# A change to a kernel

A Trainium2 kernel in Tile. Each change is traced through the code before it is run; then its result is given, and at the end why.

## The inputs

From the reference program:

~~~python
kernel_name = 'mk_gnn_preln_d1_gnn_r8_884bc8'
~~~

The reference program's inputs, by name, type and shape:

~~~text
x: float32 [12500, 128]
src: int32 [400000]
dst: int32 [400000]
edge_attr_32: float32 [400000, 32]
edge_weight1: float32 [400000, 1]
node_vec1: float32 [12500, 1]
L0_gnn_w_src: float32 [128, 128]
L0_gnn_b_src: float32 [128]
L0_gnn_w_dst: float32 [128, 128]
L0_gnn_fc_w1: float32 [32, 64]
L0_gnn_fc_b1: float32 [64]
L0_gnn_fc_w2: float32 [64, 64]
L0_gnn_fc_b2: float32 [64]
L0_gnn_fc_w3: float32 [64, 128]
L0_gnn_fc_b3: float32 [128]
L0_gnn_w_sep: float32 [128, 256]
L0_gnn_b_sep: float32 [256]
L0_gnn_alpha_dot: float32 [1, 8, 16]
L0_gnn_w_proj: float32 [128, 128]
L0_gnn_b_proj: float32 [128]
~~~

## The kernel

This version passes the check below. Parts that the changes do not touch are left out, as marked.

~~~python
from contextlib import ExitStack
import numpy as np
import concourse.bass as bass
import concourse.tile as tile
from concourse import mybir
from concourse.bass import ds
from concourse.masks import make_identity
from concourse._compat import with_exitstack
F32 = mybir.dt.float32
BF16 = mybir.dt.bfloat16
I32 = mybir.dt.int32
AF = mybir.ActivationFunctionType
ALU = mybir.AluOpType
AX = mybir.AxisListType
PSUM = bass.MemoryType.PSUM
DRAM = bass.MemoryType.DRAM
P = 128
C = 128
H = 8
RAD = 32
BANK = 512
FC = 64
ROW = C + H
RESTART = -(2.0**126)
SKIP = 2.0**20
LN_EPS = 1e-5
RP = 125
TPI = 125
SORT_T = 25
CH = 4
GRP = 16
T = 128
TS = 4
SEC = T * TS
W = 64
# ... lines 36 to 42 stand in the diff
    x, src, dst = a["x"], a["src"], a["dst"]
    ea, ew = a["edge_attr_32"], a["edge_weight1"]
    N, E = x.shape[0], src.shape[0]
    NB = -(-N // P)
    NT = E // P
    RC = E // RP
    NS = -(-E // SEC)
    NP = NS // 2
    NX = -(-NP // MP) * MP * PR
    assert NT * P == E and RC * RP == E and NT % TPI == 0 and NT % SORT_T == 0
    assert NB <= P and N < SKIP and E % T == 0 and NS % 34 == 0 and NP % 2 == 1
    dram = ctx.enter_context(tc.tile_pool(name="dram", bufs=1, space=DRAM))
    const = ctx.enter_context(tc.tile_pool(name="const", bufs=1))
    t_src = dram.tile([N, C], F32, name="t_src")
    t_dst = dram.tile([N + W, C], F32, name="t_dst")
    agg = dram.tile([N + W, ROW], F32, name="agg")
    xb = dram.tile([N, C], F32, name="xb")
    win = dram.tile([NS * W, ROW], F32, name="win")
    obs_d = dram.tile([2 * NS, ROW], F32, name="obs_d")
    ends_d = dram.tile([1, 2 * NS + 2], I32, name="ends_d")
    max_d = dram.tile([H, 2 * NS], F32, name="max_d")
    sc_d = [dram.tile([MP // 2, P, SEC], F32, name=f"sc_d{i}") for i in range(2)]
    dstp = dram.tile([E + 2, 1], I32, name="dstp")
    same = dram.tile([1, NX + 1], BF16, name="same")
    src_s = dram.tile([E, 1], I32, name="src_s")
    ew_s = dram.tile([E, 1], F32, name="ew_s")
    ea_s = dram.tile([E, RAD], F32, name="ea_s")
    NF = N // P
    tail = N - NF * P
    assert NB == NF + 1
    XG = 14
    groups = [(t, min(t + XG, NF)) for t in range(0, NF, XG)]
    x_v = x[0:NF * P, :].rearrange("(p t) c -> p t c", t=NF)
    xb_v = xb[0:NF * P, :].rearrange("(p t) c -> p t c", t=NF)
    quads = [(t, min(t + 4, NB)) for t in range(0, NB, 4)]
    Q = len(quads)
    def rows(t):
        return P if t < NF else tail
    def blocks(t0, t1):
        return [(P, t0, min(t1, NF))] * (t0 < NF) + [(tail, NF, NB)] * (t1 > NF)
    ident = const.tile([P, P], F32, name="ident")
    make_identity(nc, ident)
    eps = const.tile([P, 1], F32, name="eps")
    nc.vector.memset(eps, LN_EPS)
    ones = const.tile([P, P], F32, name="ones")
    nc.vector.memset(ones, 1.0)
    carry = const.tile([P, 3, 1], F32, name="carry")
    nc.vector.memset(carry, 0.0)
    bad = const.tile([1, 1], I32, name="bad")
    lane = const.tile([P, P], F32, name="lane")
    nc.gpsimd.iota(lane, pattern=[[1, P]], base=0, channel_multiplier=0,
                   allow_small_or_imprecise_dtypes=True)
    part = const.tile([P, 1], F32, name="part")
    nc.gpsimd.iota(part, pattern=[[0, 1]], base=0, channel_multiplier=1,
                   allow_small_or_imprecise_dtypes=True)
    part8 = const.tile([P, 1], F32, name="part8")
    nc.vector.tensor_scalar(part8, part, float(H), None, op0=ALU.mult)
    spread = const.tile([MQ, P], BF16, name="spread")
    below = const.tile([MQ, P], F32, name="below")
    nc.vector.tensor_scalar(below, lane[:MQ, :], part8[:MQ], None, op0=ALU.subtract)
    above = const.tile([MQ, P], F32, name="above")
    nc.vector.tensor_scalar(above, below, 0.0, None, op0=ALU.is_ge)
    nc.vector.scalar_tensor_tensor(spread, below, float(H), above, op0=ALU.is_lt, op1=ALU.mult)
    zc = 5
    assert N % RP == 0 and N // RP % zc == 0
    z = const.tile([RP, zc * ROW], F32, name="z")
    nc.gpsimd.memset(z, 0.0)
    base = const.tile([1, 2, NP], I32, name="base")
    def zero(i):
        av = agg[0:N, :].rearrange("(p t) c -> p (t c)", p=RP)
        nc.sync.dma_start(out=av[:, i * zc * ROW:(i + 1) * zc * ROW], in_=z)
        if i == 0:
            nc.sync.dma_start(out=agg[N:N + W, :], in_=z[:W, 0:ROW])
    NZ = N // RP // zc
    def mark():
        with tc.tile_pool(name="mark", bufs=1) as mp:
            cur = mp.tile([RP, RC], I32, name="cur")
            prev = mp.tile([RP, RC], I32, name="prev")
            nc.sync.dma_start(out=cur, in_=dstp[1:E + 1, :].rearrange("(p c) o -> p (c o)", p=RP))
            nc.sync.dma_start(out=prev, in_=dstp[0:E, :].rearrange("(p c) o -> p (c o)", p=RP))
# ... lines 123 to 126 left out
    with tc.tile_pool(name="node", bufs=2) as np_, tc.tile_pool(name="node1", bufs=1) as n1, \
# ... lines 128 to 191 left out
        assert NB % 2 == 0
# ... lines 193 to 216 left out
        def turn(i):
            t0, t1 = quads[i]
            h = hs.pop(i)
# ... lines 220 to 284 left out
        NE = 2 * NS
        NC = -(-NE // P)
        ids = const.tile([P, NC], I32, name="ids")
        def places():
            to = n1.tile([NC, 2, P], I32, name="to")
            nc.vector.memset(to, -1)
            for j in range(2):
                nc.sync.dma_start(out=to[0:NC - 1, j, :], in_=ends_d[:, 1 + j:1 + j + (NC - 1) * P]
                                  .rearrange("o (g p) -> (o g) p", p=P))
                nc.sync.dma_start(out=to[NC - 1:NC, j, 0:NE - (NC - 1) * P],
                                  in_=ends_d[:, 1 + j + (NC - 1) * P:1 + j + NE])
            on = n1.tile([NC, P], F32, name="on")
            nc.vector.tensor_tensor(on, to[:, 0, :], to[:, 1, :], op=ALU.is_equal)
            nc.vector.scalar_tensor_tensor(on, on, SKIP, to[:, 0, :], op0=ALU.mult, op1=ALU.add)
            pt = nps.tile([P, NC], F32, name="pb", bufs=1)
            nc.tensor.transpose(pt, on, ident[:NC, :NC])
# ... lines 301 to 304 left out
        tgt = const.tile([P, NP], F32, name="tgt")
# ... lines 306 to 381 left out
    def edges(src_r, ew_r, ea_t, key):
# ... lines 383 to 385 left out
        with tc.tile_pool(name=f"idx_{key}", bufs=1) as ip, \
                tc.tile_pool(name=f"ld_{key}", bufs=3) as lp, \
                tc.tile_pool(name=f"gt_{key}", bufs=6) as gp, \
                tc.tile_pool(name=f"sb_{key}", bufs=2) as sp, \
# ... lines 390 to 431 left out
            def front(c):
# ... lines 433 to 435 left out
                gs, gd = gathered.pop(c)
# ... lines 437 to 476 left out
            def scores(c):
                t0, n = chunks[c]
                w = n * P
                mT, al = fronts.pop(c)
# ... lines 481 to 485 left out
                if c:
                    last, lw = states[c - 1][0], chunks[c - 1][1] * P
                    nc.vector.tensor_copy(X[:, 0, 0:1], last[:, 0, lw:lw + 1])
# ... lines 489 to 498 left out
                nc.scalar.activation(ex[:, :, :w], ex[:, :, :w], AF.Exp)
                states[c] = (X, ex, mT)
            def sums(c):
# ... lines 502 to 508 left out
                if c:
                    last, lw = states[c - 1][0], chunks[c - 1][1] * P
                    ini = [last[:, k, lw:lw + 1] for k in (1, 2)]
# ... lines 512 to 539 left out
            NC = len(chunks)
            for g in range(2):
                loads(g)
            for c in range(min(4, NC)):
                gather(c)
            for c0 in range(0, NC + 4, 2):
                for c in (c0, c0 + 1):
                    if c < NC:
                        g, o = divmod(chunks[c][0], GRP)
                        if o == 0 and (g + 2) * GRP < TPI:
                            loads(g + 2)
                    if 4 <= c + 4 < NC:
                        gather(c + 4)
                for c in (c0, c0 + 1):
                    if c < NC:
                        front(c)
                for c in (c0 - 2, c0 - 1):
                    if 0 <= c < NC:
                        scores(c)
                for c in (c0 - 2, c0 - 1):
                    if 0 <= c < NC:
                        sums(c)
                for c in (c0 - 4, c0 - 3):
                    if 0 <= c < NC:
# ... lines 564 to 580 left out
            above = k1.tile([P, P], F32, name="above")
# ... lines 582 to 642 left out
                    at = k2.tile([P, NB], F32, name="at")
# ... lines 644 to 664 left out
    def windows():
# ... lines 666 to 669 left out
        assert tiles(NP - 1, 0) == TS and 0 < tiles(NP - 1, 1) < TS
        with tc.tile_pool(name="ps", bufs=1, space=PSUM) as pp, \
                tc.manual_schedule(), ExitStack() as held, ExitStack() as work:
            lp = held.enter_context(tc.tile_pool(name="ld", bufs=2, side="right"))
            sp = work.enter_context(tc.tile_pool(name="wk2", bufs=2))
# ... lines 675 to 677 left out
            eTs, h1s, h2s, ohT, m3, mr, mTs, als, S_all, sms, Ps, Pem, pvx, ohs, accs, xs, Ms, pms, p3s, rads, rel, locs, made = (
# ... lines 679 to 704 left out
            def prep_turn(u):
                rows = made.pop(u)
# ... lines 707 to 711 left out
            def loc_turn(u):
                o = BANK // 2 + u % 2 * P
                locs[u] = bank[:T, o:o + P]
                nc.tensor.transpose(locs[u], rel.pop(u), ident)
# ... lines 716 to 748 left out
            def split_md(k, i):
# ... lines 750 to 752 left out
                elif i == 1:
                    mr[k] = lp.tile([P, C], F32, name="mr")
                    nc.vector.tensor_sub(mr[k], md.pop(k), m3[k][:, 0, :])
                elif i == 2:
                    nc.scalar.copy(m3[k][:, 1, :], mr[k])
                else:
                    nc.vector.tensor_sub(m3[k][:, 2, :], mr.pop(k), m3[k][:, 1, :])
# ... lines 760 to 769 left out
            def e_T(k):
                ev = e_g.pop(k)
# ... lines 772 to 786 left out
            def mlp2(k):
                p2 = pp.tile([P, 2, BANK], F32, name="p3")
                h1 = h1s.pop(k)
# ... lines 790 to 808 left out
            def radial(k):
                p3 = p3s.pop(k)
                rads[k] = rad = sp.tile([C, PR], F32, name="rad", bufs=1)
                for f in range(2):
                    n = tiles(k, f) * T
                    s = slice(f * SEC, f * SEC + n)
                    nc.vector.scalar_tensor_tensor(rad[:, s], p3[:, f, 0:n], b3, w_g[k][:, s],
                                                   op0=ALU.add, op1=ALU.mult)
            def sources(k, f):
                pms[k, f] = pp.tile([C, SEC], F32, name=f"pm{f}")
                gs = gath.pop((k, f))
                for t in range(tiles(k, f)):
                    nc.tensor.matmul(pms[k, f][:, t * T:(t + 1) * T], gs[:, t, :], ident,
                                     start=(t == 0), stop=False, is_transpose=True, skip_group_check=True)
            def message(k):
                for j in range(3):
                    for f in range(2):
                        s, n = slice(f * W, (f + 1) * W), tiles(k, f) * T
                        nc.tensor.matmul(pms[k, f][:, 0:n], m3[k][s, j, :], ohT[k][s, 0:n],
                                         start=False, stop=(j == 2), skip_group_check=True)
                rad = rads.pop(k)
                mTs[k] = sp.tile([C, PR], F32, name="mT", bufs=LAG + 1)
                for f in range(2):
                    n = tiles(k, f) * T
                    s = slice(f * SEC, f * SEC + n)
                    nc.vector.scalar_tensor_tensor(mTs[k][:, s], pms.pop((k, f))[:, 0:n], b_n, rad[:, s],
                                                   op0=ALU.add, op1=ALU.mult)
            def alphas(k, f):
                pa = pp.tile([C, SEC], F32, name="pa")
                n = tiles(k, f) * T
                nc.tensor.matmul(pa[:, 0:n], w_a, mTs[k][:, f * SEC:f * SEC + n], start=True, stop=True)
                sl = sp.tile([C, SEC], F32, name="sl")
                nc.scalar.activation(sl[:, 0:n], pa[:, 0:n], AF.Silu, bias=b_a, scale=1.0)
                return pa[:, 0:n], sl[:, 0:n]
            def alphas_sum(k, f, pa, sl):
                al = sp.tile([C, SEC], F32, name="al", bufs=6)[:, 0:tiles(k, f) * T]
                nc.vector.scalar_tensor_tensor(al, pa, 0.25, sl, op0=ALU.mult, op1=ALU.add)
                als[2 * k + f] = al
            def scores(k):
                ps = pp.tile([P, SEC], F32, name="m1")
                js = range(4 if has(k) else 2)
                ns = [tiles(k - 1 + j // 2, j % 2) * T for j in js]
                for j in js:
                    nc.tensor.matmul(ps[32 * j:32 * j + 32, 0:ns[j]], w_s, als.pop(2 * k - 2 + j),
                                     start=True, stop=True)
                Sp = sp.tile([P, SEC], F32, name="Sp")
                m, b = k // MP, k % MP // 2
                if m == LAST_M:
                    if b == 0:
                        S_all[m] = sp.tile([P, SEC], F32, name="S")
                        nc.vector.memset(S_all[m], 0.0)
                    for j0 in range(0, len(ns), 2):
                        for n0, n1, j1 in ((0, ns[j0 + 1], j0 + 2), (ns[j0 + 1], ns[j0], j0 + 1)):
                            if n0 < n1:
                                q = slice(32 * j0, 32 * j1)
                                nc.scalar.activation(Sp[q, n0:n1], ps[q, n0:n1], AF.Identity, bias=b_s[q], scale=1.0)
                    for j in js:
                        q = 32 * b + H * j
                        nc.sync.dma_start(out=S_all[m][q:q + H, 0:ns[j]], in_=Sp[32 * j:32 * j + H, 0:ns[j]])
                    return
                nc.scalar.activation(Sp, ps, AF.Identity, bias=b_s, scale=1.0)
                nc.sync.dma_start(out=sc_d[m % 2][b], in_=Sp)
                if b == MP // 2 - 1:
                    S_all[m] = sp.tile([P, SEC], F32, name="S")
                    at = sc_d[m % 2][0]
                    at = bass.AP(at.tensor, at.offset, [[32 * SEC, MQ], [SEC, H], [1, SEC]])
                    nc.sync.dma_start(out=S_all[m], in_=at)
            def load_sm(m):
                sms[m] = sp.tile([MQ, SEC + 1], BF16, name="sm")
                at = same[0:1, m * MQ * SEC:m * MQ * SEC + 1]
                nc.sync.dma_start(out=sms[m], in_=bass.AP(at.tensor, at.offset, [[SEC, MQ], [1, SEC + 1]]))
            def spread_marks(m, o):
                pt = pp.tile([P, SEC], F32, name="m1")
                nc.tensor.matmul(pt, spread, sms[m][:, o:o + SEC], start=True, stop=True)
                return pt
            def softmax_up(m):
                Ms[m] = sp.tile([P, 2, SEC], F32, name="M")
                nc.vector.tensor_tensor_scan(Ms[m][:, 0, :], spread_marks(m, 0), S_all[m], RESTART,
                                             op0=ALU.add, op1=ALU.max)
            def softmax_down(m):
                M = Ms[m]
# ... lines 890 to 899 stand in the diff
                    for e, q0, q1, o in ((0, 0, n, 0), (1, 0, whole, SEC - 1),
                                         (1, whole, n, E - 1 - (NS - 1) * SEC)):
                        if q1 > q0:
                            at = max_d[0:1, (m * MQ + q0) * 2 + e:(m * MQ + q0) * 2 + e + 1]
                            at = bass.AP(at.tensor, at.offset, [[2, q1 - q0], [2 * NS, H], [1, 1]])
                            nc.sync.dma_start(out=at, in_=M[q0 * H:q1 * H, 1, o:o + 1])
            def softmax_T(m, i):
                pt = half[:T, :].rearrange("p (t q) -> p t q", t=TS // 2)
                t0 = i * (TS // 2)
                for t in range(TS // 2):
                    nc.tensor.transpose(pt[:, t, :], Ps[m][:, (t0 + t) * T:(t0 + t + 1) * T], ident)
                if i == 0:
                    Pem[m] = sp.tile([T, TS, MQ, H], F32, name="Pem")
                nc.scalar.copy(Pem[m][:, t0:t0 + TS // 2].rearrange("p t q h -> p t (q h)"), pt)
            def weights(c):
                pvx[c] = sp.tile([T, 2, TS, ROW], F32, name="pvx", bufs=3)
                q = c % MP * 2
                for f in range(2):
                    nc.scalar.copy(pvx[c][:, f, :, C:ROW], Pem[c // MP][:, :, q + f, :])
            def one_hot(c):
                loc = locs[c // 16]
                ohs[c] = sp.tile([T, 8, W], F32, name="oh", bufs=2)
                t0 = c % 16 * 8
                nc.vector.tensor_tensor(
                    ohs[c][:, :, 0:W - 1], lane[:T, 0:W - 1].unsqueeze(1).to_broadcast([T, 8, W - 1]),
                    loc[:, t0:t0 + 8].unsqueeze(2).to_broadcast([T, 8, W - 1]), op=ALU.is_equal)
                nc.vector.tensor_tensor(
                    ohs[c][:, :, W - 1].rearrange("p (f t) -> p f t", f=2),
                    loc[:, t0:t0 + 8].rearrange("p (f t) -> p f t", f=2),
                    far[:T, 2 * c:2 * c + 2].unsqueeze(2).to_broadcast([T, 2, TS]), op=ALU.is_equal)
            def values(c, f):
                V = pp.tile([T, TS, C], F32, name="V") if c < NP - LAG else \
                    pp.tile([T, TS, C], F32, name=f"pm{f}")
                n = tiles(c, f)
                for t in range(n):
                    o = f * SEC + t * T
                    nc.tensor.matmul(V[:, t, :], mTs[c][:, o:o + T], w_v, start=True, stop=True)
                q = c % MP * 2 + f
                nc.vector.tensor_mul(
                    pvx[c][:, f, 0:n, 0:C].rearrange("p t (h k) -> p t h k", h=H),
                    V[:, 0:n, :].rearrange("p t (h k) -> p t h k", h=H),
                    Pem[c // MP][:, 0:n, q, :].unsqueeze(3).to_broadcast([T, n, H, C // H]))
            def sums(c):
                acc = half[:, 0:ROW]
                for t in range(TS):
                    for f in range(2):
                        n = tiles(c, f)
                        if t < n:
                            nc.tensor.matmul(acc[f * W:(f + 1) * W, :], ohs[c][:, f * TS + t, :],
                                             pvx[c][:, f, t, :], start=(t == 0), stop=(t == n - 1),
                                             skip_group_check=True)
                ob = sp.tile([P, ROW], F32, name="ob", bufs=3)
                nc.vector.tensor_add(ob, acc, bare)
                accs[c] = ob
            def store_win(c):
                nc.sync.dma_start(out=win[c * P:(c + 1) * P, :], in_=accs[c])
            def store(c, f):
                at = nc.sync.value_load(base[0:1, f, c:c + 1])
                st = nc.sync.dma_start(out=agg[ds(at, W - 1), :], in_=accs[c][f * W:(f + 1) * W - 1, :])
                if 2 * c + 1 >= (NC - 1) * (P // 2):
                    tc.declare_no_dep(st.ins, group="combined", reason="its rows follow those of the blocks")
            def load_x(i):
                xs[i] = lp.tile([P, 4, C], F32, name="xs", bufs=1)
                for n, t0, t1 in blocks(*quads[i]):
                    o = quads[i][0]
                    nc.sync.dma_start(out=xs[i][:n, t0 - o:t1 - o, :],
                                      in_=x_v[:, t0:t1, :] if n == P else x[NF * P:N, :].unsqueeze(1))
            def add_x(i):
                t = xs.pop(i)
                for n, t0, t1 in blocks(*quads[i]):
                    u = t[:n, t0 - quads[i][0]:t1 - quads[i][0], :]
                    for j in range(t1 - t0):
                        nc.vector.tensor_add(u[:, j, :], u[:, j, :], b_out[:n])
                    nc.sync.dma_start(out=xb_v[:, t0:t1, :] if n == P else xb[NF * P:N, :].unsqueeze(1), in_=u)
            LAST_M = (NP - 1) // MP
            rows_w = win.rearrange("(s w) c -> s w c", w=W)
            nodes, differ, cuts, mxs, ups, des, rrs, tots = ({} for _ in range(8))
            SB = P // 4
            LATE = SB + LAG + 2
            def width(g):
                return min(P, NE - g * P)
            def small():
                return half.rearrange("p (k q) -> p k q", k=2)
            def block_load(g):
                w, e0 = width(g), g * P
                nodes[g] = sp.tile([P, P + 2], I32, name="node", bufs=1)
                nc.sync.dma_start(out=nodes[g][:, 0:w + 2], in_=ends_d[0:1, e0:e0 + w + 2].to_broadcast([P, w + 2]))
                mxs[g] = sp.tile([P, P], F32, name="mx", bufs=2)
                at = max_d[0:1, e0:e0 + 1]
                nc.sync.dma_start(out=mxs[g][:, 0:w], in_=bass.AP(
                    at.tensor, at.offset, [[NE, H], [0, C // H], [1, w]]))
            def block_rows(g):
                q = width(g) // 2
                s = g * (P // 2)
                rrs[g] = sp.tile([P, ROW], F32, name="rr", bufs=1)
                for i in range(2):
# ... lines 996 to 1002 stand in the diff
                ups[g] = sp.tile([P, P + 1], F32, name="up", bufs=2)
                if g:
                    nc.vector.tensor_copy(ups[g][:, 0:1], ups[g - 1][:, P:P + 1])
                else:
                    nc.vector.memset(ups[g][:, 0:1], 0.0)
                nc.vector.tensor_tensor_scan(ups[g][:, 1:1 + w], cuts[g][:, 0:w], mxs[g][:, 0:w],
                                             ups[g][:, 0:1] if g else RESTART, op0=ALU.add, op1=ALU.max)
            def block_factors(g):
                w, up, mx = width(g), ups[g], mxs[g][:, 0:width(g)]
                de = des[g] = sp.tile([P, P], F32, name="de", bufs=2)[:, 0:w]
# ... lines 1013 to 1021 stand in the diff
                nc.scalar.copy(rx[:w].rearrange("p (h k) -> p h k", h=H),
                               rr[:w, C:ROW].unsqueeze(2).to_broadcast([w, H, C // H]))
                pt = small()
# ... lines 1025 to 1030 stand in the diff
                                         pt[:, k, 0:w].rearrange("p (i s) -> p i s", i=2),
                                         mx[:, 0:w].rearrange("p (s i) -> p i s", i=2))
            def block_totals(g):
                w, de = width(g), des.pop(g)
                for k, r in enumerate(tots[g]):
                    nc.vector.tensor_tensor_scan(r[:, 0:w], de, r[:, 0:w],
                                                 tots[g - 1][k][:, P - 1:P] if g else 0.0, op0=ALU.mult, op1=ALU.add)
            def block_rows_out(g, ob):
                w = width(g)
                po = small().rearrange("p k q -> p (k q)")
                nc.tensor.transpose(po[:w, 0:C], tots[g][0][:, 0:w], ident)
                nc.tensor.matmul(po[:w, C:ROW], tots[g][1][:, 0:w], ident[:, 0:P:P // H], start=True, stop=True)
                nc.scalar.copy(ob[:w, :], po[:w, 0:ROW])
            def block_out(g):
                ob = sp.tile([P, ROW], F32, name="obk", bufs=1)
                block_rows_out(g, ob)
                nc.sync.dma_start(out=obs_d[g * P:(g + 1) * P, :], in_=ob)
            def scatter(g):
                w = width(g)
                st = nc.gpsimd.indirect_dma_start(
                    out=agg[0:N, :], in_=comb[g][:w, :], in_offset=None,
                    out_offset=bass.IndirectOffsetOnAxis(ap=ids[:w, g:g + 1], axis=0),
                    bounds_check=N - 1, oob_is_err=False)
                tc.declare_no_dep(st.ins, group="combined", reason="each node's row is written once")
                tc.add_to_no_dep_group("combined", st.ins)
            comb = {}
            def combined(g):
# ... lines 1058 to 1065 stand in the diff
            for k in range(2):
                load_e(k)
            def step(k):
                c = k - LAG
                if has(c - 2) and k <= NP:
                    store_win(c - 2)
                    store(c - 2, 0)
                if k % 16 == 4 and has(k + 12):
                    prep_load((k + 12) // 16)
                if k == 2:
                    prep_load(0)
                if has(k + 2):
                    load_w(k + 2)
                if has(k + 4):
                    load_md(k + 4)
                if k % 2 and has(k + 3):
                    load_d((k + 3) // 2)
                if has(k + 4) and (k + 4) % MP == 0:
                    load_sm((k + 4) // MP)
                if has(c - 2) and k <= NP:
                    store(c - 2, 1)
                if 0 <= 2 * k < NZ:
                    for i in range(2 * k, min(2 * k + 2, NZ)):
                        zero(i)
                if k % 16 == 8 and has(k + 8):
                    prep_turn((k + 8) // 16)
                if k == 4:
                    prep_make(0)
                if k % 16 == 7 and has(k + 9):
                    prep_make((k + 9) // 16)
                i, q = divmod(k - 40, MP)
                if 0 <= i < Q and q == 0:
                    load_x(i)
                if 0 <= i < Q and q == 7:
                    add_x(i)
                if k % 16 == LAG - 1 and has(k - LAG + 1):
                    loc_turn(k // 16)
                if has(k + 1):
                    split_md(k + 1, 0)
                m, r = divmod(k, MP)
                if k >= NP:
                    m, r = LAST_M + 1, k - NP + 1
                if has(c):
                    weights(c)
                    values(c, 0)
                if has(k - 1):
                    sl = alphas(k - 1, 0)
                if has(k):
                    sources(k, 0)
                if has(k + 2):
                    gather(k + 2, 0)
                if has(k + 1):
                    split_md(k + 1, 1)
                if has(k - 1):
                    alphas_sum(k - 1, 0, *sl)
                if has(k + 1):
# ... lines 1122 to 1127 stand in the diff
                    one_hot_T(k + 1)
                if has(k):
                    radial(k)
                if has(c - 1):
                    sums(c - 1)
                    if k >= NP:
                        store_win(c - 1)
                        store(c - 1, 0)
                        store(c - 1, 1)
                if has(c):
                    one_hot(c)
                if 0 <= k - 2 < NP - 1 and k % 2 == 1:
                    scores(k - 2)
# ... lines 1141 to 1150 stand in the diff
                    sources(k, 1)
                if has(k + 2):
                    gather(k + 2, 1)
                if has(k + 3):
                    e_T(k + 3)
                if has(k + 6) and k >= -4:
                    load_e(k + 6)
                if has(k + 1):
                    split_md(k + 1, 3)
                if has(k - 1) and k < NP:
# ... lines 1161 to 1177 stand in the diff
                step(k)
            held.close()
            tail_pool = held.enter_context(tc.tile_pool(name="fin1", bufs=1, side="right"))
            x_fin = tail_pool.tile([P, NB, C], F32, name="x_fin")
            x_loads = load_xb(x_fin)
            last = NC - 1
            def out_rows(g):
                block_rows_out(g, combined(g))
                scatter(g)
            jobs = {
# ... lines 1188 to 1201 stand in the diff
                if j in jobs:
                    jobs[j]()
                if 0 <= j - 2 < NC - 2:
                    nc.sync.dma_start(out=combined(j - 2), in_=obs_d[(j - 2) * P:(j - 1) * P, :])
                    scatter(j - 2)
                if j >= 3:
                    next(x_loads, None)
            for _ in x_loads:
                pass
            block_rows(last)
            block_columns(last)
            block_totals(last)
            out_rows(last)
            work.close()
            with tc.tile_pool(name="fin", bufs=3) as fp:
                final(fp, x_fin, lambda i: pp.tile([P, 4, P], F32, name=("pm0", "pm1", "V")[i % 3]),
                      lambda i: pp.tile([P, 4, C], F32, name=("p3", "pa", "m1")[i % 3]))
    XQ = 12
    out_v = out[0:NF * P, :].rearrange("(p t) c -> p t c", t=NF)
    agg_v = agg[0:NF * P, :].rearrange("(p t) c -> p t c", t=NF)
    def load_xb(x_fin):
        for t0, t1 in groups:
            nc.scalar.dma_start(out=x_fin[:, t0:t1, :], in_=xb_v[:, t0:t1, :])
            yield
        nc.scalar.dma_start(out=x_fin[:tail, NF, :], in_=xb[NF * P:N, :])
        yield
    def final(fp, x_fin, turned, product):
        starts = list(range(0, NB, XQ))
        gs, qs, qTs = {}, {}, {}
        def load_g(i):
            gs[i] = fp.tile([P, XQ, ROW], F32, name="g", bufs=len(starts))
            for n, t0, t1 in blocks(starts[i], min(starts[i] + XQ, NB)):
                o = starts[i]
                nc.sync.dma_start(out=gs[i][:n, t0 - o:t1 - o, :],
                                  in_=agg_v[:, t0:t1, :] if n == P else agg[NF * P:N, :].unsqueeze(1))
        def quotients(i):
            r = fp.tile([P, XQ, H], F32, name="r")
            qs[i] = fp.tile([P, XQ, C], F32, name="q")
            g = gs.pop(i)
            for n, t0, t1 in blocks(starts[i], min(starts[i] + XQ, NB)):
                s = slice(t0 - starts[i], t1 - starts[i])
                m = t1 - t0
                nc.vector.tensor_scalar(r[:n, s, :], g[:n, s, C:ROW], 1e-16, None, op0=ALU.add)
                nc.vector.reciprocal(r[:n, s, :], r[:n, s, :])
                nc.vector.tensor_mul(
                    qs[i][:n, s, :].rearrange("p t (h k) -> p (t h) k", h=H),
                    g[:n, s, 0:C].rearrange("p t (h k) -> p t h k", h=H),
                    r[:n, s, :].unsqueeze(3).to_broadcast([n, m, H, C // H]))
        def turn(i):
            t0, t1 = quads[i]
            q, o = qs[t0 // XQ], t0 // XQ * XQ
            pt = turned(i)
            for t in range(t0, t1):
                n = rows(t)
                nc.tensor.transpose(pt[:, t - t0, :n], q[:n, t - o, :], ident[:n, :n])
            w = (t1 - t0 - 1) * P + rows(t1 - 1)
            qTs[i] = fp.tile([P, 4, P], F32, name="qT")
            nc.scalar.copy(qTs[i].rearrange("p u n -> p (u n)")[:, :w], pt.rearrange("p u n -> p (u n)")[:, :w])
        def finish(i):
            t0, t1 = quads[i]
            qT = qTs.pop(i)
            py = product(i)
            for t in range(t0, t1):
                n = rows(t)
                nc.tensor.matmul(py[:n, t - t0, :], qT[:, t - t0, :n], w_proj, start=True, stop=True)
            for n, u0, u1 in blocks(t0, t1):
                y = x_fin[:n, u0:u1, :]
                nc.vector.tensor_add(y, py[:n, u0 - t0:u1 - t0, :], y)
                nc.sync.dma_start(out=out_v[:, u0:u1, :] if n == P else out[NF * P:N, :].unsqueeze(1), in_=y)
        for i in range(len(starts)):
            load_g(i)
        quotients(0)
        turn(0)
        for i in range(Q):
            if i % 3 == 1 and i // 3 + 1 < len(starts):
                quotients(i // 3 + 1)
            if i + 1 < Q:
                turn(i + 1)
            finish(i)
    unfit = nc.values_load(bad[0:1, 0:1], min_val=0, max_val=2 * E)
# ... lines 1282 to 1313 left out
                  lambda i: fps.tile([P, 4, C], F32, name="py"))
# ... lines 1315 to 1345 left out
~~~

## The check

Each version is built for the chip and then run in the instruction-level simulator with its race detector on. The run must end, and the outputs must be finite and agree with the reference within bounds. A version can fail by a data race, a semaphore race, a deadlock, NaN or inf, wrong values, a read of memory that it has not written, or a refusal by the build. The simulator fills memory that was never written with NaN and refuses most reads of bytes that still belong to an earlier tile. Tile gives a tile its slot at its first write; tiles of one tag take their slots in the order in which the code first writes them, while other ready work may be reordered; a deadlock over slots is found when the kernel is built.

## Change 1, to the kernel above

~~~diff
--- before.py
+++ after.py
@@ -36,7 +36,7 @@
 PR = 2 * SEC
 MP = 8
 MQ = 2 * MP
-LAG = 13
+LAG = 12
 @with_exitstack
 def gnn_kernel(ctx: ExitStack, tc: tile.TileContext, a: dict, out: bass.AP):
     nc = tc.nc
@@ -890,10 +890,11 @@
                 nc.vector.tensor_tensor_scan(M[:, 1, ::-1], spread_marks(m, 1)[:, ::-1], M[:, 0, ::-1], RESTART,
                                              op0=ALU.add, op1=ALU.max)
             def softmax_exp(m):
+                Ps[m] = sp.tile([P, SEC], F32, name="Pr", bufs=1)
+                nc.scalar.activation(Ps[m], Ms[m][:, 0, :], AF.Exp)
+            def softmax_sub(m):
                 M = Ms[m]
                 nc.vector.tensor_sub(M[:, 0, :], S_all[m], M[:, 1, :])
-                Ps[m] = sp.tile([P, SEC], F32, name="Pr", bufs=1)
-                nc.scalar.activation(Ps[m], M[:, 0, :], AF.Exp)
                 with nc.allow_non_contiguous_dma(reason="the maxima at the sections' ends"):
                     n = min(MQ, NS - m * MQ)
                     whole = MQ if n == MQ else n - 1
@@ -996,7 +997,7 @@
                     nc.sync.dma_start(out=rrs[g][i * q:(i + 1) * q, :], in_=rows_w[s:s + q, i * (W - 1), :])
             def block_maxima(g):
                 w, node = width(g), nodes.pop(g)
-                differ[g] = sp.tile([P, P + 1], BF16, name="differ", bufs=1)
+                differ[g] = sp.tile([P, P + 1], BF16, name="differ", bufs=2)
                 nc.vector.tensor_tensor(differ[g][:, 0:w], node[:, 1:w + 1], node[:, 0:w], op=ALU.not_equal)
                 cuts[g] = sp.tile([P, P], BF16, name="cuts", bufs=1)
                 nc.vector.tensor_scalar(cuts[g][:, 0:w], differ[g][:, 0:w], RESTART, None, op0=ALU.mult)
@@ -1013,9 +1014,10 @@
                 nc.vector.tensor_add(de, up[:, 0:w], cuts.pop(g)[:, 0:w])
                 nc.vector.tensor_sub(de, de, up[:, 1:1 + w])
                 nc.vector.tensor_sub(mx, mx, up[:, 1:1 + w])
-                nc.scalar.activation(de, de, AF.Exp)
+            def block_exp(g):
+                nc.scalar.activation(des[g], des[g], AF.Exp)
+                mx = mxs[g][:, 0:width(g)]
                 nc.scalar.activation(mx, mx, AF.Exp)
-                nc.vector.tensor_mul(mx[:, 1:w:2], mx[:, 1:w:2], differ.pop(g)[:, 1:w:2])
             def block_columns(g):
                 w, rr = width(g), rrs.pop(g)
                 rx = sp.tile([P, C], F32, name="rx", bufs=1)
@@ -1025,6 +1027,7 @@
                 nc.tensor.transpose(pt[:, 0, 0:w], rr[:w, 0:C], ident[:w, :w])
                 nc.tensor.transpose(pt[:, 1, 0:w], rx[:w, :], ident[:w, :w])
                 mx = mxs.pop(g)
+                nc.vector.tensor_mul(mx[:, 1:w:2], mx[:, 1:w:2], differ.pop(g)[:, 1:w:2])
                 tots[g] = [sp.tile([P, P], F32, name=n, bufs=2) for n in ("rn", "rd")]
                 for k, r in enumerate(tots[g]):
                     nc.vector.tensor_mul(r[:, 0:w].rearrange("p (s i) -> p i s", i=2),
@@ -1058,8 +1061,8 @@
                 comb[g] = tail_pool.tile([P, ROW], F32, name="comb", bufs=2)
                 return comb[g]
             stages = {0: lambda g: (block_load(g), block_rows(g)), 2: block_maxima, 4: block_factors,
-                      5: block_columns, 6: block_totals, 8: block_out}
-            assert LAST_M * MP == (NC - 1) * SB and NP - LAST_M * MP < MP and LATE + (NC - 3) * SB + 8 < NP
+                      6: block_columns, 7: block_totals, 9: block_out}
+            assert LAST_M * MP == (NC - 1) * SB and NP - LAST_M * MP < MP and LATE + (NC - 3) * SB + 9 < NP and (LATE + 5) % MP == 3
             def has(k):
                 return 0 <= k < NP
             prep[0] = idx0
@@ -1122,6 +1125,11 @@
                     split_md(k + 1, 2)
                 if has(k + 2):
                     mlp1(k + 2)
+                j, o = divmod(k - LATE, SB)
+                if has(k - MP) and r == 3:
+                    softmax_exp(m - 1)
+                    if 0 <= j < NC - 2 and o == 5:
+                        block_exp(j)
                 if has(k):
                     mlp3(k)
                 if has(k + 1):
@@ -1141,10 +1149,10 @@
                 if k == NP:
                     alphas_sum(k - 1, 1, *alphas(k - 1, 1))
                     scores(k)
+                if has(k - MP) and r == 2:
+                    softmax_up(m - 1)
                 if has(c):
                     values(c, 1)
-                if has(k - MP) and r == 4:
-                    softmax_T(m - 1, 0)
                 if has(k - 1) and k < NP:
                     sl = alphas(k - 1, 1)
                 if has(k):
@@ -1161,17 +1169,16 @@
                     alphas_sum(k - 1, 1, *sl)
                 if has(k):
                     message(k)
+                if has(k - MP) and r == 3:
+                    softmax_T(m - 1, 0)
                 if has(k + 1):
                     mlp2(k + 1)
-                if has(k - MP) and r == 4:
-                    softmax_T(m - 1, 1)
                 if has(k - MP):
                     if r == 2:
-                        softmax_up(m - 1)
+                        softmax_down(m - 1)
+                        softmax_sub(m - 1)
                     elif r == 3:
-                        softmax_down(m - 1)
-                        softmax_exp(m - 1)
-                j, o = divmod(k - LATE, SB)
+                        softmax_T(m - 1, 1)
                 if 0 <= j < NC - 2 and o in stages:
                     stages[o](j)
             for k in range(-5, NP):
@@ -1188,14 +1195,15 @@
                 0: lambda: block_load(last - 1),
                 1: lambda: block_maxima(last - 1),
                 2: lambda: block_factors(last - 1),
-                5: lambda: block_load(last),
-                6: lambda: block_maxima(last),
-                7: lambda: (block_factors(last), block_rows(last - 1)),
-                8: lambda: block_columns(last - 1),
-                9: lambda: block_totals(last - 1),
-                10: lambda: out_rows(last - 1),
+                3: lambda: block_exp(last - 1),
+                4: lambda: block_load(last),
+                5: lambda: block_maxima(last),
+                6: lambda: (block_factors(last), block_exp(last), block_rows(last - 1)),
+                7: lambda: block_columns(last - 1),
+                8: lambda: block_totals(last - 1),
+                9: lambda: out_rows(last - 1),
             }
-            assert SB * (NC - 1) + LAG + 1 == NP + 7
+            assert SB * (NC - 1) + LAG + 1 == NP + 6
             for k in range(NP, NP + LAG + 1):
                 step(k)
                 j = k - NP
~~~

### Trace

1. The hunks in order.
- `LAG = 12`: touches `c = k - LAG`, tag "mT" (`bufs=LAG + 1`), `LATE`, the `loc_turn` test, the V/pm choice, and the tail trip count.
- `softmax_exp` is split: Exp into "Pr", and `softmax_sub` (subtraction plus the `max_d` stores).
- "differ" goes to 2 bufs.
- `block_exp` is split off from `block_factors`, and the `differ` product moves to `block_columns`.
- `stages` keys become 6, 7, 9, with new asserts.
- In `step`, `j, o`, `softmax_exp` and `block_exp` are placed before `mlp3`. `softmax_up` goes before `values(c, 1)`, and `softmax_T` runs at r == 3, around `mlp2`.
- The tail jobs are renumbered and the assert becomes `NP + 6`.

2. Sizes. The old assert `SB * (NC - 1) + 13 + 1 == NP + 7` gives NP = 32(NC-1)+7. NS % 34 == 0 makes NP a multiple of 17, and NE <= P·NC holds. The smallest solution is NP = 391, NS = 782, NE = 1564, NC = 13, LAST_M = 48 (48·8 = 384 = 12·32). The next solution has NP = 935; 391 serves as the example, and the relations below are modular. New assert: 384+13 = 397 = 391+6, true. LATE = 46; 46+10·32+9 = 375 < 391; 51 % 8 = 3. All asserts hold.

3. Is Pem ready one step sooner? For group m, `scores` with b == 3 has argument 8m+7 at k = 8m+9, which issues the load of `S_all[m]`. At k = 8m+10 `softmax_up`, `softmax_down` and `softmax_sub` run. At 8m+11 `softmax_exp` and both `softmax_T` calls run. `weights(8m)` runs at k = 8m+12. For m = 0 these are 9, 10, 11, 12. For the last group, `scores(NP)` is at 391, r = 2 at 392, r = 3 at 393, and `weights(384)` at 396. `has(k - MP)` holds there, since 385 < 391. Exp reads `Ms[m][:, 0, :]` one step after `tensor_sub` wrote it, so it sees the difference and not the raw scan. This closes.

4. Slots of the softmax tiles. Pem (2 bufs): `Pem[m]` at 8m+11 takes the slot of m-2, whose last reader is c = 8m-9 at k = 8m+3. "sm": `load_sm(m)` at 8m-4, and m-2 was last read at 8m-6. "S": S48 is first written at k = 387, and S46 was last read at 378. "M": M[m] at 8m+10, while M[m-2] was done by 8m-5. "Pr" has one buffer, written every eight steps after both transposes of the previous group. Nothing requires a later release.

5. Does moving `softmax_up` clash on PSUM tag "m1"? At r == 2, k is even below NP, and `scores(k-2)` needs k odd. In the tail k = 392 is even too. The second `spread_marks` matmul waits for the up scan, which waits for `S_all` and the first matmul. All of these stand earlier in program order, so no cycle forms.

6. The shared `half` region. At r == 3 PE order is `sums(c-1)`, `softmax_T(m-1, 0)`, `mlp2`, `softmax_T(m-1, 1)`. Between the two halves stands the ACT copy of the first into Pem, and the second transposes wait on it. `locs` sit in the same bank from column 256. By the Trainium skill's PSUM page, a starting write clears the written-bits of the whole bank in its quadrants. Could that hit an open sum? The sums group is issued without any other PE write between its matmuls, and matmuls complete in order. The transposes accumulate nothing. It closes.

7. `loc_turn`: k % 16 == 11, so u = 0 at k = 11, and `one_hot(0)` is at k = 12. At u = 24, k = 395 and 395//16 = 24, with `one_hot(384)` at 396. `locs[u-2]` is last read for c = 16u-17 at k = 16u-5, before 16u+11. The producer of `rel` is in left-out lines, but every printed preparation call (k = 2 and 4 for u = 0; 16u-12, 16u-9 and 16u-8 otherwise) precedes k = 11 or 16u+11.

8. mT: 13 slots. At step k, `values(k-12)` reads first and `message(k)` then takes the slot of k-13, read one step before. `values` switches to pm tags at c >= 379, that is k >= 391, where `sources` has ended.

9. Do stores come before the zeroing of `agg`? The first `store(0, ...)` is at k = 14. N <= 16384 gives NZ <= 26, so `zero` ends by k = 12, earlier in the sync program with the agg dependency.

10. Block j in the loop. `block_load` at 46+32j needs maxima of groups up to 4j+3, stored at 32j+34. `block_rows` needs windows up to c = 32j+31; `store_win(c-2)` gives k = c+14 = 32j+45, one step earlier. Maxima are at o = 2, factors at 4, `block_exp` at 5, columns at 6, totals at 7, out at 9. `block_exp` is nested under r == 3, and k = 51+32j always has r = 3, the last being k = 371 for j = 10. No exponential is skipped. `j, o` are not rebound before the final `stages[o](j)`.

11. `block_exp` on `des[g]`: the stored value is already `[:, 0:w]`, so the partial last block (w = 28) touches only written columns, and `mx` is sliced to width. The product with `differ` follows Exp in program order on the same `mx`, on the same odd columns. The value is unchanged.

12. Tail, with windows stored as c = 378+j after `step`. `block_rows(11)` at j = 6 needs c <= 383, stored at j = 5. `block_rows(12)` after the loop needs c = 390, stored at j = 12, the last trip. `block_load(12)` at j = 4 needs group 48's maxima, stored at j = 1. Loads for `obs_d` blocks: j-2 runs 0..10 over j = 2..12, exactly the eleven blocks below NC-2.

13. Tail slots. `differ[12]` is written at j = 5 while `differ[11]` lives until columns at j = 7; two buffers hold both. "node" is free after j = 1, before j = 4. "cuts" is popped at j = 2, before j = 5. "mx", "de" and "up" have two each, with block 10's stages finished by step 375 and `ups[10]` last read at j = 1. "rr" has one: taken at 6, read at 7, next after the loop. "comb" has two, in order.

14. No-dep group: at `out_rows(11)` (j = 9) the last store is c = 387; the old version had 377+10 = 387 at j = 10. Stores with c <= 383 (j <= 5) still keep their order against scatters, and the final scatter is not excused from the stores, which are never added to the group. Is there a new overlap? Stores from c = 388 stay after it with rows past block 11, so none appears.

15. Space: "differ" adds about 258 bytes before padding, and mT loses a buffer of 4096 bytes. The sum falls.

16. Nothing was found. The riskiest access is `weights(8m)` reading Pem one step after its making, closed by `softmax_T(m - 1, 1)` at r == 3, k = 8m+11. Next is `block_rows(last - 1)` at j = 6, closed by `store_win(383)` at j = 5. The remaining risk lies in uses of LAG or `rel` in unprinted lines. The forecast is a pass.

Verdict before the run: it passes the check (chance of passing: 88 in 100).

### Result

The version passed the check. It also gave the right result on a Trainium2 chip.

## Why change 1 passed

A near version deadlocked:

~~~text
DeadlockException: Deadlock detected!
Tile pm0_57970 (needed by I-57971, InstMatmult from kernel.py::937) is waiting for a slot of tag 'pm0' (without tag= or offset=, a tile's tag is its name) of pool 'ps' (bufs=1); all of that tag's slots are held by pm0_57920.
Tile differ_57904 (needed by I-57905, InstTensorTensor from kernel.py::1001) is waiting for a slot of tag 'differ' (without tag= or offset=, a tile's tag is its name) of pool 'wk2' (bufs=1); all of that tag's slots are held by differ_57720.
If the tiles on a line above must be live at the same time, raise bufs= for their tag or give some of them another tag.
  line 1351, in kernel: with tile.TileContext(nc) as tc:
~~~

From that version to this one:

~~~diff
--- before.py
+++ after.py
@@ -998,5 +998,5 @@
             def block_maxima(g):
                 w, node = width(g), nodes.pop(g)
-                differ[g] = sp.tile([P, P + 1], BF16, name="differ", bufs=1)
+                differ[g] = sp.tile([P, P + 1], BF16, name="differ", bufs=2)
                 nc.vector.tensor_tensor(differ[g][:, 0:w], node[:, 1:w + 1], node[:, 0:w], op=ALU.not_equal)
                 cuts[g] = sp.tile([P, P], BF16, name="cuts", bufs=1)
~~~

The riskiest place is "differ". The change moves its last reader, `differ.pop(g)[:, 1:w:2]`, from `block_factors` to `block_columns`. In the tail `block_maxima(last)` runs at j = 5, but `block_columns(last - 1)` only at j = 7, so two tiles are live at once. `bufs=2` holds both.

With `bufs=1` the near version's build stopped. The message says that `differ_57904`, needed by the InstTensorTensor at `kernel.py::1001`, waits for the slot held by `differ_57720`; likely these are blocks 12 and 11. The reader that would free the slot stands later on VectorE, and the code is under `tc.manual_schedule()`. The "pm0" line fits: its holder `pm0_57920` is numbered after I-57905, so likely its VectorE reader in `values` is queued behind that instruction and the next `values` matmul waits in turn.

In the earlier kernel one buffer sufficed, because `block_factors(last - 1)` at j = 2 read the tile before `block_maxima(last)` at j = 6. The rule comes from the message and the code: under `tc.manual_schedule()`, at a tile's first write its tag needs at least one slot for that tile and one for each earlier tile whose last reader is issued later on the same engine, or on another engine behind an instruction that waits for this write.

The other moved deadline, Pem, holds: both `softmax_T` halves run at k = 8m+11 and `weights(8m)` at 8m+12; for the last group, 48, they run at 393 and 396.

The trace in hindsight. Step 13 decided it: differ[12] written at j = 5, differ[11] live until j = 7, two buffers. Step 4 is false in "written every eight steps": Pr of group 47 is written at k = 387 and of group 48 at k = 393, six steps, still after the transposes at 387. Its 8m+10 for M and 8m+11 for Pem likewise fail for group 48, which runs at 392 and 393 as step 3 says; the slots are free by then all the same. Step 6 assumed that `half` and `bank` share a bank, whose definition is left out. Step 7 saw no producer of `rel`. Step 14 guessed how the no-dep group works and took the rows from the reason strings. The passing check settles these doubts for the simulated inputs, and the chip run gave the right result.

To carry over. When a tile's last reader is moved to a later stage, check each hand-numbered schedule, the tail above all, for the next tile of that tag being first written before that reader, and count its `bufs` against this.
